# A change to a kernel

A Trainium2 kernel in raw Bass. Each change is traced through the code before it is run; then its result is given, and at the end why.

## The inputs

The reference program's inputs, by name, type and shape:

~~~text
dense_ctx: float32 [2048, 16]
ids: int32 [2048, 32]
tbl_0: float32 [125000, 32]
tbl_1: float32 [1000, 32]
tbl_2: float32 [1000, 32]
tbl_3: float32 [12500, 32]
tbl_4: float32 [1000, 32]
tbl_5: float32 [1000, 32]
tbl_6: float32 [1250, 32]
tbl_7: float32 [1250, 32]
tbl_8: float32 [1250, 32]
tbl_9: float32 [125000, 32]
tbl_10: float32 [12500, 32]
tbl_11: float32 [125000, 32]
tbl_12: float32 [12500, 32]
tbl_13: float32 [12500, 32]
tbl_14: float32 [1250, 32]
tbl_15: float32 [1250, 32]
tbl_16: float32 [1000, 32]
tbl_17: float32 [125000, 32]
tbl_18: float32 [125000, 32]
tbl_19: float32 [12500, 32]
tbl_20: float32 [1250, 32]
tbl_21: float32 [1250, 32]
tbl_22: float32 [1000, 32]
tbl_23: float32 [1250, 32]
tbl_24: float32 [125000, 32]
tbl_25: float32 [125000, 32]
tbl_26: float32 [12500, 32]
tbl_27: float32 [1250, 32]
tbl_28: float32 [1000, 32]
tbl_29: float32 [1250, 32]
tbl_30: float32 [1000, 32]
tbl_31: float32 [1000, 32]
W_top1: float32 [145, 512]
b_top1: float32 [512]
W_top2: float32 [512, 256]
b_top2: float32 [256]
W_top3: float32 [256, 1]
L0_rec_W0: float32 [128, 1024]
L0_rec_b0: float32 [128]
L0_rec_W1: float32 [128, 2048]
L0_rec_b1: float32 [128]
L0_rec_W2: float32 [1, 2048]
L0_rec_b2: float32 [1]
~~~

## The kernel

This version passes the check below.

~~~python
import concourse.bass as bass
from concourse import mybir
from contextlib import ExitStack
def build(nc, dense_ctx, ids, tables, W_top1, b_top1, W_top2, b_top2, W_top3,
          W0, b0, W1, b1, W2, b2, out):
    f32 = mybir.dt.float32
    f32r = mybir.dt.float32r
    i32 = mybir.dt.int32
    ALU = mybir.AluOpType
    ACT = mybir.ActivationFunctionType
    AX = mybir.AxisListType
    BATCH, F = ids.shape
    D = tables[0].shape[1]
    ND = dense_ctx.shape[1]
    O = W0.shape[0]
    H = O // 2
    P = 128
    NBLK = BATCH // P
    DS = 8
    SPB = D // DS
    NSUP = NBLK * SPB
    W = DS * P
    HW = W // 2
    QW = W // 4
    OFF = (0, 0, F // 2, F // 2)
    FAR = (3, 7, 11, 15)
    NX, NH = 4, 4
    TURN = 4
    T1, T2 = W_top1.shape[1], W_top2.shape[1]
    M1, M2 = T1 // P, T2 // P
    L1 = [(i, t) for i in range(NX) for t in range(NH)]
    L0 = [0, None, 1, 2, 3]
    N0, N1 = len(L0), len(L1)
    STEP = N1 + N0
    PLAIN, CUT = 0, 1
    CUTS = (1, 4, 7, 10, 13, 19)
    FOLD = N1 + L0.index(None)
    KIND = [CUT if p in CUTS or p == FOLD else PLAIN for p in range(STEP)]
    RING = [4, 4]
    NRAW = 2
    assert all(SPB * KIND.count(k) % RING[k] == 0 for k in (PLAIN, CUT))
    assert SPB * KIND.count(CUT) % NRAW == 0
    GRP = 2
    PE_IN, DVE_IN, HI_IN = 4, 6, 6
    AFTER = {PE_IN: [0], PE_IN + 1: [1]}
    def runs(n, f):
        start = 0
        for p in range(1, n + 1):
            if p == n or any(b != a + 1 for a, b in zip(f(p - 1), f(p))):
                yield start, p - start
                start = p
    def x_row(i, p):
        b, r = divmod(p, 32)
        return (r + OFF[b] + (FAR[b] if i is None else i)) % F
    def PIECES(t):
        k = TURN * t
        return [(0, k, P - 16), (P - 16, P - 16 + k, 16 - k), (P - k, 0, k)]
    NPIECES = 3 * (NH - 1)
    NARR = 1 + 3 + sum(1 for i in L0 if i is not None for b in range(4) for _ in
                       runs(32, lambda r: (x_row(i, 32 * b + r), x_row(None, 32 * b + r)))) \
        + sum(1 for i, t in L1 for _ in runs(P, lambda p: (x_row(i, p), (p + TURN * t) % H)))
    ctx = ExitStack()
    with ctx:
        def sb(name, shape, dt=f32):
            return ctx.enter_context(nc.sbuf_tensor(name, shape, dt))
        def ps(name, shape):
            return ctx.enter_context(nc.psum_tensor(name, shape, f32))
        def sem(name):
            return ctx.enter_context(nc.semaphore(name))
        ids_all = sb("ids_all", [P, NBLK * F], i32)
        ids_cur = sb("ids_cur", [P, F], i32)
        dense_all = sb("dense_all", [P, NBLK * ND])
        e_gather = sb("e_gather", [P, F * D])
        e_work = sb("e_work", [P, D, P])
        dense_work = sb("dense_work", [P, 32])
        xs = sb("xs", [P, 2, NX, W])
        y_arr = sb("y_arr", [P, W])
        xm = sb("xm", [P, W])
        xq = sb("xq", [P, 4, QW])
        hs = sb("hs", [P, 2, NH, W])
        plain = sb("plain", [P, RING[PLAIN], W])
        raw = sb("raw", [P, NRAW, W])
        high = sb("high", [P, RING[CUT], W], f32r)
        low = sb("low", [P, RING[CUT], W], f32r)
        direct = sb("direct", [P, W])
        dsum = sb("dsum", [P, 2, P])
        z1h = sb("z1h", [P, HW])
        v2 = sb("v2", [P, QW])
        r2 = sb("r2", [P, QW])
        acc2 = sb("acc2", [P, QW])
        zs = sb("zs", [P, BATCH])
        zsx = sb("zsx", [64, BATCH])
        NPL, NCU = KIND.count(PLAIN), KIND.count(CUT)
        w_plain = sb("w_plain", [P, NPL, O])
        w_high = sb("w_high", [P, NCU, O], f32r)
        w_low = sb("w_low", [P, NCU, O], f32r)
        w2q = sb("w2q", [P, 2, P])
        wt1a = sb("wt1a", [P, T1])
        wt1b = sb("wt1b", [64, T1])
        wt2 = sb("wt2", [P, M1, T2])
        wt3 = sb("wt3", [P, M2])
        b0c = sb("b0c", [P, 1])
        b1c = sb("b1c", [P, 1])
        b2c = sb("b2c", [4, 1])
        bt1 = sb("bt1", [P, M1])
        bt2 = sb("bt2", [P, M2])
        ident = sb("ident", [P, P])
        sel4 = sb("sel4", [P, 4])
        stage = hs[:, :, :, :].rearrange("p a b c -> p (a b c)")
        w0s = stage[:, 0:F * F]
        w1s = stage[:, F * F:F * F + H * F]
        w1p = stage[:, F * F + H * F:F * F + 2 * H * F]
        w0p = stage[:, F * F + 2 * H * F:F * F + 2 * H * F + N0 * P]
        h1 = stage[:, 0:M1 * HW].rearrange("p (m c) -> p m c", m=M1)
        h2 = stage[:, M1 * HW:(M1 + M2) * HW].rearrange("p (m c) -> p m c", m=M2)
        y = stage[0:1, (M1 + M2) * HW:(M1 + M2) * HW + BATCH]
        Z0 = ps("Z0", [P, W])
        Z1 = ps("Z1", [P, W])
        TP = ps("TP", [P, 2 * HW])
        G = ps("G", [P, HW])
        S = ps("S", [P, HW])
        ids_in = sem("ids_in")
        w_in = sem("w_in")
        small_in = sem("small_in")
        const_ready = sem("const_ready")
        pool_step = sem("pool_step")
        gathered = sem("gathered")
        pool_held = sem("pool_held")
        sp_held = sem("sp_held")
        e_ready = sem("e_ready")
        w_arranged = sem("w_arranged")
        w_turned = sem("w_turned")
        w_cut = sem("w_cut")
        w_ready = sem("w_ready")
        t_done = sem("t_done")
        t_evac = sem("t_evac")
        dense_ready = sem("dense_ready")
        plain_done = sem("plain_done")
        raw_done = sem("raw_done")
        high_done = sem("high_done")
        low_done = sem("low_done")
        used = [sem("plain_used"), sem("cut_used")]
        h_ready = sem("h_ready")
        d0_ready = sem("d0_ready")
        y_in = sem("y_in")
        x_in = [None] + [sem(f"x_in{i}") for i in range(1, NX)]
        h_in = [sem("h_in0"), sem("h_in1")]
        z1h_ready = sem("z1h_ready")
        d1_ready = sem("d1_ready")
        summed = sem("summed")
        zs_low = sem("zs_low")
        zs_high = sem("zs_high")
        g_done = sem("g_done")
        v_done = sem("v_done")
        s_done = sem("s_done")
        r_ready = sem("r_ready")
        r_free = sem("r_free")
        zs_ready = sem("zs_ready")
        top1_done = sem("top1_done")
        h1_ready = sem("h1_ready")
        top2_done = sem("top2_done")
        h2_ready = sem("h2_ready")
        top3_done = sem("top3_done")
        y_ready = sem("y_ready")
        y_out = sem("y_out")
        def count(kind, n, s, last, p):
            return n * (SPB * KIND.count(kind)) + fixed(kind, s, last, p)
        def fixed(kind, s, last, p):
            l0 = KIND[N1:].count(kind)
            return 2 * l0 + s * KIND.count(kind) + KIND[:p].count(kind) \
                - (l0 if last and s == SPB - 1 else 0)
        def window(s, last, into):
            yield from ((s, p) for p in range(into, STEP if more(s, last) else N1))
            if not (last and s == SPB - 1):
                yield from ((s + 1, p) for p in range(into))
        def more(s, last):
            return not (last and s + 2 >= SPB)
        block = ctx.enter_context(nc.Block())
        @block.sync
        def _(sp):
            sp.dma_start(ids_all[:, :].rearrange("p (n f) -> p n f", f=F),
                         ids.rearrange("(n p) f -> p n f", p=P)).then_inc(ids_in, 16)
            sp.dma_start(w0s, W0).then_inc(w_in, 16)
            sp.dma_start(w1s[0:H, :], W1[H:O, :]).then_inc(w_in, 16)
            sp.dma_start(w1s[H:O, :], W1[0:H, :]).then_inc(w_in, 16)
            loads = [
                (dense_all[:, :].rearrange("p (n f) -> p n f", f=ND),
                 dense_ctx.rearrange("(n p) f -> p n f", p=P)),
                (b0c[:, :], b0.rearrange("(p a) -> p a", a=1)),
                (b1c[0:H, :], b1[H:O].rearrange("(p a) -> p a", a=1)),
                (b1c[H:O, :], b1[0:H].rearrange("(p a) -> p a", a=1)),
                (b2c[:, :], b2.rearrange("(p a) -> p a", a=1).to_broadcast([4, 1])),
                (wt1a[0:H, :], W_top1[H:2 * H, :]),
                (wt1a[H:O, :], W_top1[0:H, :]),
                (wt2[:, :, :], W_top2.rearrange("(k p) n -> p k n", p=P)),
                (wt3[:, :], W_top3.rearrange("(k p) a -> p (k a)", p=P)),
                (bt1[:, :], b_top1.rearrange("(k p) -> p k", p=P)),
                (bt2[:, :], b_top2.rearrange("(k p) -> p k", p=P)),
            ]
            for dst, src in loads:
                sp.dma_start(dst, src, allow_slow_non_contiguous=dst.shape[-1] < 8)\
                    .then_inc(small_in, 16)
            sp.wait_ge(const_ready, 3)
            w2v = W2.rearrange("a (h m) -> (a h) m", m=F)
            for q in range(4):
                half, c = divmod(q, 2)
                for at, n in runs(F, lambda r: (x_row(0, 32 * q + r),)):
                    m = x_row(0, 32 * q + at)
                    sp.dma_start(w2q[half * H:(half + 1) * H, c, 32 * q + at:32 * q + at + n],
                                 w2v[:, m:m + n]).then_inc(small_in, 16)
            sp.dma_start(wt1b[0:ND, :], W_top1[2 * H + 1:2 * H + 1 + ND, :]).then_inc(small_in, 16)
            sp.dma_start(wt1b[32:36, :], W_top1[2 * H:2 * H + 1, :].to_broadcast([4, T1])).then_inc(small_in, 16)
            def wait(semaphore, value):
                sp.wait_ge(semaphore, value)
                sp.sem_inc(sp_held, 1)
            def spread_x(slot, m, y_used, x_used):
                x0 = xs[:, slot, 0, :]
                wait(t_evac, m * GRP + GRP)
                y_used()
                for b in range(4):
                    src = 64 * (b // 2) + FAR[b]
                    sp.dma_start(y_arr[32 * b:32 * b + 32, :], x0[src:src + 32, :]).then_inc(y_in, 16)
                for half in range(2):
                    sp.dma_start(xm[64 * half:64 * half + 64, :], x0[64 - 64 * half:128 - 64 * half, :])\
                        .then_inc(y_in, 16)
                for i in range(1, NX):
                    x_used(i)
                    for b in range(4):
                        src = 64 * (b // 2) + i
                        sp.dma_start(xs[32 * b:32 * b + 32, slot, i, :], x0[src:src + 32, :])\
                            .then_inc(x_in[i], 16)
            def spread_h(slot, m):
                wait(h_ready, m * 2 + 2)
                for t in range(1, NH):
                    for dst, src, n in PIECES(t):
                        sp.dma_start(hs[dst:dst + n, slot, t, :], hs[src:src + n, slot, 0, :])\
                            .then_inc(h_in[slot], 16)
            for m in range(2):
                def y_used():
                    if m:
                        sp.wait_ge(plain_done, KIND[N1:].count(PLAIN))
                        sp.wait_ge(raw_done, KIND[N1:].count(CUT))
                spread_x(m, m, y_used, lambda i: None)
                spread_h(m, m)
            def one_block(n, last):
                for s in range(SPB):
                    if not more(s, last):
                        continue
                    def products(p):
                        wait(plain_done, count(PLAIN, n, s, last, p))
                        wait(raw_done, count(CUT, n, s, last, p))
                    spread_x(s % 2, n * SPB + (s + 2), lambda: products(0),
                             lambda i: products(NH * (i + 1)))
                    spread_h(s % 2, n * SPB + (s + 2))
            with sp.Fori(0, NBLK - 1) as n:
                one_block(n, False)
            one_block(NBLK - 1, True)
            sp.wait_ge(y_ready, BATCH // HW)
            sp.dma_start(out.rearrange("b a -> a b"), y).then_inc(y_out, 16)
            sp.wait_ge(y_out, 16)
        NSMALL = (13 + 6) * 16
        READY = 4
        @block.gpsimd
        def _(pool):
            pool.sem_inc(r_free, 1)
            def held():
                pool.sem_inc(pool_held, 1)
            def gather(m, fields):
                held()
                for f in fields:
                    nc.gpsimd.indirect_dma_start(
                        e_gather[:, f * D:(f + 1) * D], None, tables[f],
                        bass.IndirectOffsetOnAxis(ids_cur[:, f:f + 1], 0)).then_inc(gathered, 16)
                pool.wait_ge(gathered, m * (16 * F) + 16 * (fields[-1] + 1))
            nc.gpsimd.memset(wt1b[:, :], 0.0).then_inc(const_ready, 1)
            nc.gpsimd.memset(w2q[:, :, :], 0.0).then_inc(const_ready, 1)
            nc.gpsimd.memset(dense_work[:, :], 0.0).then_inc(const_ready, 1)
            pool.wait_ge(ids_in, 16)
            nc.gpsimd.tensor_copy(ids_cur[:, :], ids_all[:, 0:F]).then_inc(pool_step, 1)
            pool.wait_ge(pool_step, 1)
            gather(0, range(F))
            nc.gpsimd.memset(ident[:, :], 0.0).then_inc(pool_step, 1)
            pool.wait_ge(pool_step, 2)
            nc.gpsimd.affine_select(out=ident[:, :], in_=ident[:, :], compare_op=ALU.not_equal,
                                    fill=1.0, base=0, pattern=[[-1, P]], channel_multiplier=1)\
                .then_inc(const_ready, 1)
            nc.gpsimd.memset(zsx[:, :], 0.0).then_inc(const_ready, 1)
            nc.gpsimd.memset(sel4[:, :], 0.0).then_inc(pool_step, 1)
            pool.wait_ge(pool_step, 3)
            for q in range(4):
                nc.gpsimd.memset(sel4[32 * q:32 * q + 32, q:q + 1], 1.0).then_inc(const_ready, 1)
            eg = e_gather[:, :].rearrange("p (f d) -> p d f", d=D)
            def arrange(m):
                for half, first, to in ((0, 0, 0), (1, F // 2, 0), (1, 0, F // 2)):
                    n = F - first if half == 0 else F // 2
                    dst = e_work[:, :, 64 * half:64 * half + 64].rearrange("p d (b r) -> p d b r", b=2)
                    src = eg[:, :, first:first + n].unsqueeze(2).to_broadcast([P, D, 2, n])
                    nc.gpsimd.tensor_copy(dst[:, :, :, to:to + n], src).then_inc(e_ready, 1)
                nc.gpsimd.tensor_copy(dense_work[:, 0:ND], dense_all[:, bass.ds(m * ND, ND)])\
                    .then_inc(e_ready, 1)
                pool.wait_ge(e_ready, m * READY + READY)
            def fetch_ids(m, at):
                nc.gpsimd.tensor_copy(ids_cur[:, :], ids_all[:, bass.ds(m * F, F)])\
                    .then_inc(pool_step, 1)
                at += 1
                pool.wait_ge(pool_step, at)
                return at
            pool.wait_ge(const_ready, 9)
            pool.wait_ge(small_in, NSMALL)
            arrange(0)
            at = fetch_ids(1, 3)
            gather(1, range(F))
            BEGUN = at
            lo, hi = slice(0, H), slice(H, O)
            def add_direct(rows, count, slot, m, s):
                dst, src = zs[rows, bass.ds(m * P, P)], dsum[rows, slot, :]
                held()
                if s == 0:
                    nc.gpsimd.tensor_copy(dst, src).then_inc(count, 1)
                else:
                    nc.gpsimd.tensor_tensor(dst, dst, src, ALU.add).then_inc(count, 1)
                pool.wait_ge(count, m * SPB + (s + 1))
            def add_both(n, s, last):
                pool.wait_ge(summed, n * SPB + (s + 3))
                add_direct(lo, zs_low, s % 2, n, s)
                if more(s, last):
                    add_direct(hi, zs_high, s % 2, n + (s + 2) // SPB, (s + 2) % SPB)
            def add_layer2(n, s):
                rows = slice(32, 36)
                pool.wait_ge(r_ready, n * SPB + (s + 1))
                if s == 0:
                    held()
                    nc.gpsimd.tensor_copy(acc2[rows, :], r2[rows, :]).then_inc(r_free, 1)
                else:
                    nc.gpsimd.tensor_tensor(acc2[rows, :], acc2[rows, :], r2[rows, :], ALU.add)\
                        .then_inc(r_free, 1)
                pool.wait_ge(r_free, n * SPB + (1 + s + 1))
                if s == SPB - 1:
                    held()
                    nc.gpsimd.tensor_tensor(zsx[rows, bass.ds(n * P, P)], acc2[rows, 0:P],
                                            acc2[rows, P:2 * P], ALU.add).then_inc(zs_ready, 1)
                    pool.wait_ge(zs_ready, n + 1)
            BLOCK = 1
            SPREAD = {1: range(0, 8), 2: range(8, 20), 3: range(20, F)}
            def one_block(n, at, copy, fetch, last):
                for s in range(SPB):
                    if s == 1 and copy:
                        pool.wait_ge(t_done, n * (SPB * GRP) + SPB * GRP)
                        held()
                        arrange(n + 1)
                    if s == 1 and fetch:
                        at = fetch_ids(n + 2, at)
                    if fetch and s in SPREAD:
                        gather(n + 2, SPREAD[s])
                    add_both(n, s, last)
                    add_layer2(n, s)
                return at
            for g in range(2):
                pool.wait_ge(summed, g + 1)
                add_direct(hi, zs_high, g, 0, g)
            with pool.Fori(0, NBLK - 2) as n:
                one_block(n, n * BLOCK + BEGUN, True, True, False)
            at = one_block(NBLK - 2, (NBLK - 2) * BLOCK + BEGUN, True, False, False)
            one_block(NBLK - 1, at, False, False, True)
        @block.scalar
        def _(act):
            def evac_t(slot, q, gi, n_dense):
                act.wait_ge(t_done, gi + (q + 1))
                if q == 0 and n_dense is not None:
                    nc.scalar.activation(zsx[0:ND, bass.ds(n_dense * P, P)],
                                         S[32:32 + ND, QW:QW + P], ACT.Copy).then_inc(dense_ready, 1)
                for c in range(2):
                    rows = slice(32 * (2 * q + c), 32 * (2 * q + c) + 32)
                    nc.scalar.activation(xq[rows, slot, :],
                                         TP[rows, q * HW + c * QW:q * HW + (c + 1) * QW], ACT.Copy)
                half = slice(q * HW, (q + 1) * HW)
                nc.scalar.activation(xs[:, slot % 2, 0, half], TP[:, half], ACT.Copy)\
                    .then_inc(t_evac, 1)
            def evac_z0(slot, g, tiles, sums):
                act.wait_ge(used[KIND[-1]], tiles + RING[KIND[-1]])
                for part in range(2):
                    nc.scalar.activation(hs[part * H:(part + 1) * H, slot, 0, :], Z0[0:H, :], ACT.Relu,
                                         bias=b0c[0:H, :]).then_inc(h_ready, 1)
                if sums is not None:
                    act.wait_ge(summed, sums)
                nc.scalar.activation(direct[H:O, :], Z0[H:O, :], ACT.Relu,
                                     bias=b0c[H:O, :]).then_inc(d0_ready, 1)
            def high_part(n_before, fix):
                act.wait_ge(raw_done, n_before + (fix + 1))
                act.wait_ge(used[CUT], n_before + (fix + 1))
                nc.scalar.activation(high[:, fix % RING[CUT], :], raw[:, fix % NRAW, :], ACT.Copy)\
                    .then_inc(high_done, 1)
            def high_parts(n, last, tiles):
                for s, p in tiles:
                    if KIND[p] == CUT:
                        high_part(n * (SPB * KIND.count(CUT)), fixed(CUT, s, last, p))
            act.sem_inc(z1h_ready, 1)
            act.wait_ge(small_in, NSMALL)
            act.wait_ge(const_ready, 9)
            l0 = [KIND[N1:].count(k) for k in (PLAIN, CUT)]
            for g in range(2):
                for q in range(GRP):
                    evac_t(g, q, g * GRP, 0 if g == 0 else None)
                for c in range(l0[CUT]):
                    high_part(0, g * l0[CUT] + c)
                evac_z0(g, g, (g + 1) * l0[KIND[-1]], 1 if g else None)
            high_parts(0, False, [(0, p) for p in range(HI_IN)])
            def one_block(n, last):
                for s in range(SPB):
                    g = n * SPB + s
                    tiles = list(window(s, last, HI_IN))
                    lead = HI_IN - PE_IN
                    for p in range(PE_IN, N1):
                        if tiles and (more(s, last) or p + lead < N1):
                            high_parts(n, last, [tiles.pop(0)])
                        for q in AFTER.get(p, []) if more(s, last) else []:
                            if q == 0:
                                for kind, done in ((PLAIN, plain_done), (CUT, raw_done)):
                                    act.wait_ge(done, count(kind, n, s, last, NH))
                            evac_t((s + 2) % 4, q, n * (SPB * GRP) + (s + 2) * GRP,
                                   n + 1 if s + 2 == SPB else None)
                    act.wait_ge(used[KIND[N1 - 1]],
                                count(KIND[N1 - 1], n, s, last, N1) + RING[KIND[N1 - 1]])
                    act.wait_ge(summed, n * SPB + (s + 2))
                    nc.scalar.activation(direct[0:H, :], Z1[0:H, :], ACT.Relu,
                                         bias=b1c[0:H, :]).then_inc(d1_ready, 1)
                    for half in range(2):
                        last_half = nc.scalar.activation(
                            z1h[half * H:(half + 1) * H, :], Z1[H:O, half * HW:(half + 1) * HW],
                            ACT.Relu, bias=b1c[H:O, :])
                    last_half.then_inc(z1h_ready, 1)
                    high_parts(n, last, tiles[:-lead] if more(s, last) else [])
                    if more(s, last):
                        evac_z0(s % 2, n * SPB + (s + 2), count(KIND[-1], n, s, last, STEP),
                                n * SPB + (s + 2))
                        tiles = tiles[-lead:]
                    high_parts(n, last, tiles)
                    act.wait_ge(s_done, g + 1)
                    act.wait_ge(r_free, g + 1)
                    nc.scalar.activation(r2[32:36, :], S[0:4, 0:QW], ACT.Relu,
                                         bias=b2c[:, :]).then_inc(r_ready, 1)
            with act.Fori(0, NBLK - 1) as n:
                one_block(n, False)
            one_block(NBLK - 1, True)
            with act.Fori(0, BATCH // HW) as c:
                for m in range(M1):
                    act.wait_ge(top1_done, c * M1 + (m + 1))
                    src = (Z0, Z1)[m // 2][:, m % 2 * HW:(m % 2 + 1) * HW]
                    nc.scalar.activation(h1[:, m, :], src, ACT.Relu, bias=bt1[:, m:m + 1])\
                        .then_inc(h1_ready, 1)
                for m in range(M2):
                    act.wait_ge(top2_done, c * M2 + (m + 1))
                    nc.scalar.activation(h2[:, m, :], TP[:, m * HW:(m + 1) * HW], ACT.Relu,
                                         bias=bt2[:, m:m + 1]).then_inc(h2_ready, 1)
                act.wait_ge(top3_done, c + 1)
                nc.scalar.activation(y[:, bass.ds(c * HW, HW)], G[0:1, :], ACT.Copy).then_inc(y_ready, 1)
        @block.vector
        def _(dve):
            dve.wait_ge(w_in, 3 * 16)
            narranged = 0
            nc.vector.memset(w0p, 0.0).then_inc(w_arranged, 1)
            dve.wait_ge(w_arranged, 1)
            narranged += 1
            def diagonal(w, a, b, n):
                at = a * F + b
                return w[:, at:at + (F + 1) * (n - 1) + 1:F + 1]
            for t, i in enumerate(L0):
                if i is None:
                    pieces = [(32 * b, F // 2, 0, F // 2) for b in range(3)]
                else:
                    pieces = [(p, n, x_row(i, p), x_row(None, p)) for b in range(4) for p, n in
                              ((32 * b + p, n) for p, n in
                               runs(32, lambda r: (x_row(i, 32 * b + r), x_row(None, 32 * b + r))))]
                for p, n, a, b in pieces:
                    dst = w0p[:, t * P + p:t * P + p + n]
                    if a == b:
                        nc.vector.tensor_copy(dst, diagonal(w0s, a, b, n)).then_inc(w_arranged, 1)
                    else:
                        nc.vector.tensor_tensor(dst, diagonal(w0s, a, b, n), diagonal(w0s, b, a, n),
                                                ALU.add).then_inc(w_arranged, 1)
            for tile, (i, t) in enumerate(L1):
                for p, n in runs(P, lambda p: (x_row(i, p), (p + TURN * t) % H)):
                    nc.vector.tensor_copy(w1p[:, tile * P + p:tile * P + p + n],
                                          diagonal(w1s, (p + TURN * t) % H, x_row(i, p), n))\
                        .then_inc(w_arranged, 1)
            dve.wait_ge(w_turned, 2)
            turned = [(Z1, TP)[p // 8][:, p % 8 * O:(p % 8 + 1) * O] for p in range(N1)] \
                + [Z0[:, t * O:(t + 1) * O] for t in range(N0)]
            at = [0, 0]
            parts = []
            for kind, src in zip(KIND, turned):
                if kind == PLAIN:
                    nc.vector.tensor_copy(w_plain[:, at[PLAIN], :], src).then_inc(w_ready, 1)
                else:
                    nc.vector.tensor_copy(w_high[:, at[CUT], :], src).then_inc(w_cut, 1)
                    parts.append(src)
                at[kind] += 1
            dve.wait_ge(w_cut, NCU)
            for k, src in enumerate(parts):
                nc.vector.tensor_tensor(w_low[:, k, :], src, w_high[:, k, :].bitcast(f32),
                                        ALU.subtract).then_inc(w_ready, 1)
            dve.wait_ge(w_ready, NPL + NCU)
            fold = KIND[:FOLD].count(CUT)
            nc.vector.tensor_copy(w_high[32:64, fold, :], w_low[32:64, fold, :].bitcast(f32))\
                .then_inc(w_ready, 1)
            waiting = []
            def low_part():
                for n_before, fix, fold in waiting:
                    dve.wait_ge(high_done, n_before + (fix + 1))
                    rows = slice(64, P) if fold else slice(0, P)
                    part = high[rows, fix % RING[CUT], :]
                    dst = part if fold else low[:, fix % RING[CUT], :]
                    nc.vector.tensor_tensor(dst, raw[rows, fix % NRAW, :], part.bitcast(f32),
                                            ALU.subtract).then_inc(low_done, 1)
                waiting.clear()
            def product(kind, n_before, fix, in0, in1, fold=False):
                if kind == PLAIN:
                    dve.wait_ge(used[PLAIN], n_before + (fix + 1))
                    nc.vector.tensor_tensor(plain[:, fix % RING[PLAIN], :], in0, in1, ALU.mult)\
                        .then_inc(plain_done, 1)
                    low_part()
                else:
                    nc.vector.tensor_tensor(raw[:, fix % NRAW, :], in0, in1, ALU.mult)\
                        .then_inc(raw_done, 1)
                    low_part()
                    waiting.append((n_before, fix, fold))
            def layer0(slot, t, n_before, fix, m):
                i = L0[t]
                if t == 0:
                    dve.wait_ge(y_in, m * (16 * 6) + 16 * 6)
                elif i is not None:
                    dve.wait_ge(x_in[i], m * (16 * 4) + 16 * 4)
                product(KIND[N1 + t], n_before, fix, xs[:, slot, i or 0, :],
                        xm[:, :] if i is None else y_arr[:, :], i is None)
            def sum_direct(rows, slot):
                nc.vector.tensor_reduce(dsum[rows, slot, :],
                                        direct[rows, :].rearrange("p (d b) -> p b d", b=P),
                                        AX.X, ALU.add).then_inc(summed, 1)
            def tiles_of(n, last, tiles):
                for s, p in tiles:
                    n_before, fix = n * (SPB * KIND.count(KIND[p])), fixed(KIND[p], s, last, p)
                    if p >= N1:
                        layer0(s % 2, p - N1, n_before, fix, n * SPB + (s + 2))
                        continue
                    if p == 0:
                        per = 16 * NPIECES
                        dve.wait_ge(h_in[s % 2], n * (per * SPB // 2) + per * (s // 2 + 1))
                    i, t = L1[p]
                    product(KIND[p], n_before, fix, xs[:, s % 2, i, :], hs[:, s % 2, t, :])
            for g in range(2):
                for t in range(N0):
                    kind = KIND[N1 + t]
                    layer0(g, t, 0, g * KIND[N1:].count(kind) + KIND[N1:N1 + t].count(kind), g)
                dve.wait_ge(d0_ready, g + 1)
                sum_direct(slice(H, O), g)
            tiles_of(0, False, [(0, p) for p in range(DVE_IN)])
            low_part()
            def one_block(n, last):
                for s in range(SPB):
                    tiles_of(n, last, window(s, last, DVE_IN))
                    low_part()
                    dve.wait_ge(g_done, n * SPB + (s + 1))
                    nc.vector.tensor_tensor(v2[:, :], G[:, 0:QW], xq[:, s, :], ALU.mult)\
                        .then_inc(v_done, 1)
                    dve.wait_ge(d1_ready, n * SPB + (s + 1))
                    if more(s, last):
                        dve.wait_ge(d0_ready, n * SPB + (s + 3))
                        dve.wait_ge(zs_high, n * SPB + (s + 1))
                        sum_direct(slice(0, O), s % 2)
                    else:
                        dve.wait_ge(zs_low, n * SPB + (s - 1))
                        sum_direct(slice(0, H), s % 2)
            with dve.Fori(0, NBLK - 1) as n:
                one_block(n, False)
            one_block(NBLK - 1, True)
        @block.tensor
        def _(pe):
            for kind in (PLAIN, CUT):
                pe.sem_inc(used[kind], RING[kind])
            pe.wait_ge(const_ready, 9)
            pe.wait_ge(w_arranged, NARR)
            for t in range(N0):
                last = nc.tensor.transpose(Z0[:, t * O:(t + 1) * O], w0p[:, t * P:(t + 1) * P],
                                           ident[:, :])
            last.then_inc(w_turned, 1)
            for t in range(N1):
                bank = (Z1, TP)[t // 8]
                last = nc.tensor.transpose(bank[:, t % 8 * O:(t % 8 + 1) * O], w1p[:, t * P:(t + 1) * P],
                                           ident[:, :])
            last.then_inc(w_turned, 1)
            def turn(s, q):
                if s == 0 and q == 0:
                    nc.tensor.matmul(S[32:64, QW:QW + P], dense_work[:, :], ident[:, :],
                                     start=True, stop=True)
                for e in range(4):
                    last = nc.tensor.transpose(TP[:, q * HW + e * P:q * HW + (e + 1) * P],
                                               e_work[:, DS * s + 4 * q + e, :], ident[:, :])
                last.then_inc(t_done, 1)
            def tile(n_before, fix, p):
                Z, first, end = (Z1, 0, N1) if p < N1 else (Z0, N1, STEP)
                kind = KIND[p]
                w = KIND[:p].count(kind)
                slot = fix % RING[kind]
                if kind == PLAIN:
                    passes = [(w_plain, plain, plain_done)]
                elif p == FOLD:
                    passes = [(w_high, high, low_done)]
                else:
                    passes = [(w_high, high, high_done), (w_low, high, None), (w_high, low, low_done)]
                for k, (wt, features, done) in enumerate(passes):
                    if done is not None:
                        pe.wait_ge(done, n_before + (fix + 1))
                    for b in range(2):
                        cols = slice(b * HW, (b + 1) * HW)
                        last = nc.tensor.matmul(Z[:, cols], wt[:, w, :], features[:, slot, cols],
                                                start=(p == first and k == 0),
                                                stop=(p == end - 1 and k == len(passes) - 1))
                last.then_inc(used[kind], 1)
            pe.wait_ge(w_ready, NPL + NCU + 1)
            pe.wait_ge(e_ready, READY)
            for g in range(2):
                for q in range(GRP):
                    if g:
                        pe.wait_ge(t_evac, q + 1)
                    turn(g, q)
                if g:
                    pe.wait_ge(d0_ready, g)
                for t in range(N0):
                    kind = KIND[N1 + t]
                    tile(0, g * KIND[N1:].count(kind) + KIND[N1:N1 + t].count(kind), N1 + t)
            def layer2_products(n, s):
                pe.wait_ge(z1h_ready, n * SPB + (s + 2))
                for c in range(2):
                    last = nc.tensor.matmul(G[:, 0:QW], w2q[:, c, :], z1h[:, c * QW:(c + 1) * QW],
                                            start=(c == 0), stop=(c == 1))
                last.then_inc(g_done, 1)
            def tile_of(n, s, last, p):
                if p == 0:
                    pe.wait_ge(z1h_ready, n * SPB + (s + 1))
                if p == N1:
                    pe.wait_ge(d0_ready, n * SPB + (s + 2))
                tile(n * (SPB * KIND.count(KIND[p])), fixed(KIND[p], s, last, p), p)
            for p in range(PE_IN):
                tile_of(0, 0, False, p)
            def one_block(n, last):
                for s in range(SPB):
                    after = (s, N1 + 1) if more(s, last) else (s + 1, 1)
                    for here, p in window(s, last, PE_IN):
                        tile_of(n, here, last, p)
                        for q in AFTER.get(p, []) if here == s and more(s, last) else []:
                            if q == 0 and s + 2 == SPB:
                                pe.wait_ge(e_ready, n * READY + 2 * READY)
                            pe.wait_ge(t_evac, n * (SPB * GRP) + (s + 1) * GRP + (q + 1))
                            turn((s + 2) % SPB, q)
                        if (here, p) == after:
                            layer2_products(n, s)
                    if last and s == SPB - 1:
                        layer2_products(n, s)
                    pe.wait_ge(v_done, n * SPB + (s + 1))
                    nc.tensor.matmul(S[0:4, 0:QW], sel4[:, :], v2[:, :], start=True, stop=True)\
                        .then_inc(s_done, 1)
            with pe.Fori(0, NBLK - 1) as n:
                one_block(n, False)
            one_block(NBLK - 1, True)
            pe.wait_ge(zs_ready, NBLK)
            pe.wait_ge(zs_low, NSUP)
            pe.wait_ge(zs_high, NSUP)
            pe.wait_ge(dense_ready, NBLK)
            pe.wait_ge(z1h_ready, NSUP + 1)
            with pe.Fori(0, BATCH // HW) as c:
                for m in range(M1):
                    dst = (Z0, Z1)[m // 2][:, m % 2 * HW:(m % 2 + 1) * HW]
                    nc.tensor.matmul(dst, wt1a[:, m * P:(m + 1) * P], zs[:, bass.ds(c * HW, HW)],
                                     start=True, stop=False)
                    nc.tensor.matmul(dst, wt1b[:, m * P:(m + 1) * P], zsx[:, bass.ds(c * HW, HW)],
                                     start=False, stop=True).then_inc(top1_done, 1)
                for k in range(M1):
                    pe.wait_ge(h1_ready, c * M1 + (k + 1))
                    for m in range(M2):
                        last = nc.tensor.matmul(TP[:, m * HW:(m + 1) * HW], wt2[:, k, m * P:(m + 1) * P],
                                                h1[:, k, :], start=(k == 0), stop=(k == M1 - 1))
                        if k == M1 - 1:
                            last.then_inc(top2_done, 1)
                for k in range(M2):
                    pe.wait_ge(h2_ready, c * M2 + (k + 1))
                    last = nc.tensor.matmul(G[0:1, :], wt3[:, k:k + 1], h2[:, k, :],
                                            start=(k == 0), stop=(k == M2 - 1))
                last.then_inc(top3_done, 1)
_INS = (["dense_ctx", "ids"] + [f"tbl_{f}" for f in range(32)]
        + ["W_top1", "b_top1", "W_top2", "b_top2", "W_top3"]
        + [f"L0_rec_{w}" for w in ("W0", "b0", "W1", "b1", "W2", "b2")])
def kernel(**inputs):
    import numpy as _np
    import concourse.bacc as _bacc
    from concourse import mybir as _mybir
    from concourse.bass_utils import run_bass_kernel_spmd as _run
    nc = _bacc.Bacc("TRN2", target_bir_lowering=False, num_devices=1)
    arrays, aps = {}, {}
    for name in _INS:
        a = _np.ascontiguousarray(inputs[name])
        arrays[f"in_{name}"] = a
        aps[name] = nc.dram_tensor(f"in_{name}", a.shape, _mybir.dt.from_np(a.dtype), kind="ExternalInput").ap()
    batch = inputs["ids"].shape[0]
    out = nc.dram_tensor("out_y", (batch, 1), _mybir.dt.float32, kind="ExternalOutput").ap()
    build(nc, aps["dense_ctx"], aps["ids"], [aps[f"tbl_{f}"] for f in range(32)],
          *[aps[name] for name in _INS[34:]], out)
    r = _run(nc, [arrays], core_ids=[0])
    return r.results[0]["out_y"]
~~~

## The check

Each version is built for the chip and then run in the instruction-level simulator with its race detector on. The run must end, and the outputs must be finite and agree with the reference within bounds. A version can fail by a data race, a semaphore race, a deadlock, NaN or inf, wrong values, a read of memory that it has not written, or a refusal by the build. The simulator fills memory that was never written with NaN and refuses most reads of bytes that still belong to an earlier tile.

## Change 1, to the kernel above

~~~diff
--- before.py
+++ after.py
@@ -33,7 +33,7 @@
     N0, N1 = len(L0), len(L1)
     STEP = N1 + N0
     PLAIN, CUT = 0, 1
-    CUTS = (1, 4, 7, 10, 13, 19)
+    CUTS = (1, 3, 6, 9, 12, 15)
     FOLD = N1 + L0.index(None)
     KIND = [CUT if p in CUTS or p == FOLD else PLAIN for p in range(STEP)]
     RING = [4, 4]
@@ -120,9 +120,12 @@
         G = ps("G", [P, HW])
         S = ps("S", [P, HW])
         ids_in = sem("ids_in")
+        dense_in = sem("dense_in")
         w_in = sem("w_in")
         small_in = sem("small_in")
         const_ready = sem("const_ready")
+        ident_ready = sem("ident_ready")
+        cleared = sem("cleared")
         pool_step = sem("pool_step")
         gathered = sem("gathered")
         pool_held = sem("pool_held")
@@ -175,17 +178,23 @@
                 yield from ((s + 1, p) for p in range(into))
         def more(s, last):
             return not (last and s + 2 >= SPB)
+        def arrangement(sup):
+            src = e_gather[:, :].rearrange("p (f d) -> p d f", d=D)[:, sup * DS:(sup + 1) * DS, :]
+            dst = e_work[:, sup * DS:(sup + 1) * DS, :].rearrange("p d (h b r) -> p d h b r", h=2, b=2)
+            for half, first, to, n in ((0, 0, 0, F), (1, F // 2, 0, F // 2), (1, 0, F // 2, F // 2)):
+                yield (dst[:, :, half, :, to:to + n],
+                       src[:, :, first:first + n].unsqueeze(2).to_broadcast([P, DS, 2, n]))
         block = ctx.enter_context(nc.Block())
         @block.sync
         def _(sp):
             sp.dma_start(ids_all[:, :].rearrange("p (n f) -> p n f", f=F),
                          ids.rearrange("(n p) f -> p n f", p=P)).then_inc(ids_in, 16)
+            sp.dma_start(dense_all[:, :].rearrange("p (n f) -> p n f", f=ND),
+                         dense_ctx.rearrange("(n p) f -> p n f", p=P)).then_inc(dense_in, 16)
             sp.dma_start(w0s, W0).then_inc(w_in, 16)
             sp.dma_start(w1s[0:H, :], W1[H:O, :]).then_inc(w_in, 16)
             sp.dma_start(w1s[H:O, :], W1[0:H, :]).then_inc(w_in, 16)
             loads = [
-                (dense_all[:, :].rearrange("p (n f) -> p n f", f=ND),
-                 dense_ctx.rearrange("(n p) f -> p n f", p=P)),
                 (b0c[:, :], b0.rearrange("(p a) -> p a", a=1)),
                 (b1c[0:H, :], b1[H:O].rearrange("(p a) -> p a", a=1)),
                 (b1c[H:O, :], b1[0:H].rearrange("(p a) -> p a", a=1)),
@@ -213,34 +222,36 @@
             def wait(semaphore, value):
                 sp.wait_ge(semaphore, value)
                 sp.sem_inc(sp_held, 1)
-            def spread_x(slot, m, y_used, x_used):
+            def spread_y(slot, m, used):
                 x0 = xs[:, slot, 0, :]
                 wait(t_evac, m * GRP + GRP)
-                y_used()
+                used()
                 for b in range(4):
                     src = 64 * (b // 2) + FAR[b]
                     sp.dma_start(y_arr[32 * b:32 * b + 32, :], x0[src:src + 32, :]).then_inc(y_in, 16)
                 for half in range(2):
                     sp.dma_start(xm[64 * half:64 * half + 64, :], x0[64 - 64 * half:128 - 64 * half, :])\
                         .then_inc(y_in, 16)
+            def spread_x(slot, m, used):
+                wait(t_evac, m * GRP + GRP)
                 for i in range(1, NX):
-                    x_used(i)
+                    used(i)
                     for b in range(4):
                         src = 64 * (b // 2) + i
-                        sp.dma_start(xs[32 * b:32 * b + 32, slot, i, :], x0[src:src + 32, :])\
-                            .then_inc(x_in[i], 16)
+                        sp.dma_start(xs[32 * b:32 * b + 32, slot, i, :],
+                                     xs[src:src + 32, slot, 0, :]).then_inc(x_in[i], 16)
             def spread_h(slot, m):
                 wait(h_ready, m * 2 + 2)
                 for t in range(1, NH):
                     for dst, src, n in PIECES(t):
                         sp.dma_start(hs[dst:dst + n, slot, t, :], hs[src:src + n, slot, 0, :])\
                             .then_inc(h_in[slot], 16)
+            spread_y(0, 0, lambda: None)
+            spread_x(0, 0, lambda i: None)
+            spread_x(1, 1, lambda i: None)
+            l0 = [KIND[N1:].count(k) for k in (PLAIN, CUT)]
+            spread_y(1, 1, lambda: (sp.wait_ge(plain_done, l0[PLAIN]), sp.wait_ge(raw_done, l0[CUT])))
             for m in range(2):
-                def y_used():
-                    if m:
-                        sp.wait_ge(plain_done, KIND[N1:].count(PLAIN))
-                        sp.wait_ge(raw_done, KIND[N1:].count(CUT))
-                spread_x(m, m, y_used, lambda i: None)
                 spread_h(m, m)
             def one_block(n, last):
                 for s in range(SPB):
@@ -249,8 +260,8 @@
                     def products(p):
                         wait(plain_done, count(PLAIN, n, s, last, p))
                         wait(raw_done, count(CUT, n, s, last, p))
-                    spread_x(s % 2, n * SPB + (s + 2), lambda: products(0),
-                             lambda i: products(NH * (i + 1)))
+                    spread_y(s % 2, n * SPB + (s + 2), lambda: products(0))
+                    spread_x(s % 2, n * SPB + (s + 2), lambda i: products(NH * (i + 1)))
                     spread_h(s % 2, n * SPB + (s + 2))
             with sp.Fori(0, NBLK - 1) as n:
                 one_block(n, False)
@@ -258,8 +269,8 @@
             sp.wait_ge(y_ready, BATCH // HW)
             sp.dma_start(out.rearrange("b a -> a b"), y).then_inc(y_out, 16)
             sp.wait_ge(y_out, 16)
-        NSMALL = (13 + 6) * 16
-        READY = 4
+        NSMALL = (12 + 6) * 16
+        READY = 3 * SPB + 1
         @block.gpsimd
         def _(pool):
             pool.sem_inc(r_free, 1)
@@ -275,27 +286,19 @@
             nc.gpsimd.memset(wt1b[:, :], 0.0).then_inc(const_ready, 1)
             nc.gpsimd.memset(w2q[:, :, :], 0.0).then_inc(const_ready, 1)
             nc.gpsimd.memset(dense_work[:, :], 0.0).then_inc(const_ready, 1)
+            nc.gpsimd.memset(ident[:, :], 0.0).then_inc(pool_step, 1)
+            pool.wait_ge(pool_step, 1)
+            nc.gpsimd.affine_select(out=ident[:, :], in_=ident[:, :], compare_op=ALU.not_equal,
+                                    fill=1.0, base=0, pattern=[[-1, P]], channel_multiplier=1)\
+                .then_inc(ident_ready, 1)
             pool.wait_ge(ids_in, 16)
             nc.gpsimd.tensor_copy(ids_cur[:, :], ids_all[:, 0:F]).then_inc(pool_step, 1)
-            pool.wait_ge(pool_step, 1)
+            pool.wait_ge(pool_step, 2)
             gather(0, range(F))
-            nc.gpsimd.memset(ident[:, :], 0.0).then_inc(pool_step, 1)
-            pool.wait_ge(pool_step, 2)
-            nc.gpsimd.affine_select(out=ident[:, :], in_=ident[:, :], compare_op=ALU.not_equal,
-                                    fill=1.0, base=0, pattern=[[-1, P]], channel_multiplier=1)\
-                .then_inc(const_ready, 1)
-            nc.gpsimd.memset(zsx[:, :], 0.0).then_inc(const_ready, 1)
-            nc.gpsimd.memset(sel4[:, :], 0.0).then_inc(pool_step, 1)
-            pool.wait_ge(pool_step, 3)
-            for q in range(4):
-                nc.gpsimd.memset(sel4[32 * q:32 * q + 32, q:q + 1], 1.0).then_inc(const_ready, 1)
-            eg = e_gather[:, :].rearrange("p (f d) -> p d f", d=D)
             def arrange(m):
-                for half, first, to in ((0, 0, 0), (1, F // 2, 0), (1, 0, F // 2)):
-                    n = F - first if half == 0 else F // 2
-                    dst = e_work[:, :, 64 * half:64 * half + 64].rearrange("p d (b r) -> p d b r", b=2)
-                    src = eg[:, :, first:first + n].unsqueeze(2).to_broadcast([P, D, 2, n])
-                    nc.gpsimd.tensor_copy(dst[:, :, :, to:to + n], src).then_inc(e_ready, 1)
+                for sup in range(SPB):
+                    for dst, src in arrangement(sup):
+                        nc.gpsimd.tensor_copy(dst, src).then_inc(e_ready, 1)
                 nc.gpsimd.tensor_copy(dense_work[:, 0:ND], dense_all[:, bass.ds(m * ND, ND)])\
                     .then_inc(e_ready, 1)
                 pool.wait_ge(e_ready, m * READY + READY)
@@ -305,10 +308,8 @@
                 at += 1
                 pool.wait_ge(pool_step, at)
                 return at
-            pool.wait_ge(const_ready, 9)
-            pool.wait_ge(small_in, NSMALL)
-            arrange(0)
-            at = fetch_ids(1, 3)
+            at = fetch_ids(1, 2)
+            pool.wait_ge(e_ready, READY)
             gather(1, range(F))
             BEGUN = at
             lo, hi = slice(0, H), slice(H, O)
@@ -395,12 +396,16 @@
                     if KIND[p] == CUT:
                         high_part(n * (SPB * KIND.count(CUT)), fixed(CUT, s, last, p))
             act.sem_inc(z1h_ready, 1)
+            act.wait_ge(dense_in, 16)
+            act.wait_ge(const_ready, 3)
+            nc.scalar.activation(dense_work[:, 0:ND], dense_all[:, 0:ND], ACT.Copy).then_inc(e_ready, 1)
             act.wait_ge(small_in, NSMALL)
-            act.wait_ge(const_ready, 9)
+            act.wait_ge(cleared, 6)
             l0 = [KIND[N1:].count(k) for k in (PLAIN, CUT)]
             for g in range(2):
                 for q in range(GRP):
                     evac_t(g, q, g * GRP, 0 if g == 0 else None)
+            for g in range(2):
                 for c in range(l0[CUT]):
                     high_part(0, g * l0[CUT] + c)
                 evac_z0(g, g, (g + 1) * l0[KIND[-1]], 1 if g else None)
@@ -456,6 +461,11 @@
                 nc.scalar.activation(y[:, bass.ds(c * HW, HW)], G[0:1, :], ACT.Copy).then_inc(y_ready, 1)
         @block.vector
         def _(dve):
+            nc.vector.memset(zsx[:, :], 0.0).then_inc(cleared, 1)
+            nc.vector.memset(sel4[:, :], 0.0).then_inc(cleared, 1)
+            dve.wait_ge(cleared, 2)
+            for q in range(4):
+                nc.vector.memset(sel4[32 * q:32 * q + 32, q:q + 1], 1.0).then_inc(cleared, 1)
             dve.wait_ge(w_in, 3 * 16)
             narranged = 0
             nc.vector.memset(w0p, 0.0).then_inc(w_arranged, 1)
@@ -503,6 +513,11 @@
             fold = KIND[:FOLD].count(CUT)
             nc.vector.tensor_copy(w_high[32:64, fold, :], w_low[32:64, fold, :].bitcast(f32))\
                 .then_inc(w_ready, 1)
+            dve.wait_ge(gathered, 16 * F)
+            dve.wait_ge(e_ready, 1)
+            for sup in range(SPB):
+                for dst, src in arrangement(sup):
+                    nc.vector.tensor_copy(dst, src).then_inc(e_ready, 1)
             waiting = []
             def low_part():
                 for n_before, fix, fold in waiting:
@@ -577,7 +592,7 @@
         def _(pe):
             for kind in (PLAIN, CUT):
                 pe.sem_inc(used[kind], RING[kind])
-            pe.wait_ge(const_ready, 9)
+            pe.wait_ge(ident_ready, 1)
             pe.wait_ge(w_arranged, NARR)
             for t in range(N0):
                 last = nc.tensor.transpose(Z0[:, t * O:(t + 1) * O], w0p[:, t * P:(t + 1) * P],
@@ -617,12 +632,15 @@
                                                 stop=(p == end - 1 and k == len(passes) - 1))
                 last.then_inc(used[kind], 1)
             pe.wait_ge(w_ready, NPL + NCU + 1)
-            pe.wait_ge(e_ready, READY)
             for g in range(2):
+                pe.wait_ge(e_ready, 1 + 3 * (g + 1))
                 for q in range(GRP):
                     if g:
                         pe.wait_ge(t_evac, q + 1)
                     turn(g, q)
+            pe.wait_ge(small_in, NSMALL)
+            pe.wait_ge(cleared, 6)
+            for g in range(2):
                 if g:
                     pe.wait_ge(d0_ready, g)
                 for t in range(N0):
@@ -662,12 +680,13 @@
             with pe.Fori(0, NBLK - 1) as n:
                 one_block(n, False)
             one_block(NBLK - 1, True)
-            pe.wait_ge(zs_ready, NBLK)
-            pe.wait_ge(zs_low, NSUP)
-            pe.wait_ge(zs_high, NSUP)
-            pe.wait_ge(dense_ready, NBLK)
             pe.wait_ge(z1h_ready, NSUP + 1)
             with pe.Fori(0, BATCH // HW) as c:
+                per = HW // P
+                pe.wait_ge(zs_ready, c * per + per)
+                pe.wait_ge(zs_low, c * (per * SPB) + per * SPB)
+                pe.wait_ge(zs_high, c * (per * SPB) + per * SPB)
+                pe.wait_ge(dense_ready, c * per + per)
                 for m in range(M1):
                     dst = (Z0, Z1)[m // 2][:, m % 2 * HW:(m % 2 + 1) * HW]
                     nc.tensor.matmul(dst, wt1a[:, m * P:(m + 1) * P], zs[:, bass.ds(c * HW, HW)],
~~~

### Trace

1. The diff, hunk by hunk.
- `CUTS` becomes (1,3,6,9,12,15): `KIND`, the rings `plain`, `raw`, `high`, `low`, and the split weights.
- New semaphores `dense_in`, `ident_ready`, `cleared`; new generator `arrangement(sup)` over `e_gather` and `e_work`.
- SP: `dense_all` loads on `dense_in`; `spread_x` is split into `spread_y` (`y_arr`, `xm`, `y_in`) and `spread_x` (`xs`, `x_in`); the prologue order changes.
- `NSMALL` is 18*16; `READY` is 3*SPB+1.
- Pool: the identity moves early; `zsx`, `sel4` and the first arrangement leave Pool.
- ACT: fills the first `dense_work`; both `evac_t` groups come before the first high parts.
- DVE: clears `zsx` and `sel4`, and makes the first arrangement.
- PE: waits split; all prologue turns come before the tiles; top-layer waits are per chunk.

2. CUTS. N1 = 16, N0 = 5, STEP = 21, FOLD = 17. CUT positions are 1,3,6,9,12,15,17: seven again, with 14 PLAIN. SPB = D // DS = 4: 56 % 4, 28 % 4 and 28 % 2 are all zero, and the assertions hold. Layer 0 now has 4 PLAIN and 1 CUT (before: 3 and 2).

3. Tile 15 is now CUT and ends Z1. Does its low part ever come too late? DVE flushes it inside the product of tile 16, after the `y_in` wait for s+2. That DMA needs `t_evac` for s+2 and `products(0)`, both earlier than tile 15's completion. In the last block's s = 2 the next product is (3,0), and in s = 3 the trailing `low_part()` flushes it. ACT pops tiles 6..17 over p = 4..15 where `more` holds, and 6..15 otherwise, so `high` for 15 precedes the `used[CUT]` wait before `direct[0:H]`. No cycle.

4. Next, the seven tiles `tiles[:-lead]` after z1h: 18,19,20 and (s+1) 0..3. High part (s+1,3) now runs before `evac_z0`. It needs the CUT tile four back, (s,12), finished, and `raw_done` for its own product. The DVE products up to there need PLAIN slots freed through (s,18). PE reaches (s,18) after `layer2_products`, whose `z1h_ready` ACT has already raised. Closed.

5. Constants. `pool_step`: ident memset 1, ids copy 2, `fetch_ids(1, 2)` gives 3 = BEGUN. `const_ready` reaches 3, and its remaining waits ask for 3. `cleared`: 2, then four more, 6. `small_in`: ten entries in `loads`, the w2q runs and two `wt1b` loads; one transfer was removed and NSMALL fell by 16. These agree.

6. `e_ready`. ACT adds 1; DVE does `dve.wait_ge(e_ready, 1)` before adding 12. So value 1 can come only from ACT, and PE's 4 and 7 name DVE's third and sixth copies. Pool waits for 13 before `gather(1, ...)`, so `gathered` cannot pass 16*F ahead of DVE's wait, and `e_gather` is not overwritten early. Pool's later read of `dense_all` follows ACT's increment, itself after `dense_in`. `dense_work` is memset before `const_ready` 3. Each tensor_copy view has partition plus three free dims in SBUF. Closed.

7. Prologue turns. PE's g = 1 turns wait `t_evac` q+1 before rewriting a TP half, and ACT evacuates them without needing any layer-0 product. So `t_evac` can reach 4 while DVE has done no product at all. This matters for SP.

8. SP prologue now:
`spread_y(0, 0, lambda: None)`
`spread_x(0, 0, lambda i: None)`
`spread_x(1, 1, lambda i: None)`
then `spread_y(1, 1, ...)` with waits `plain_done` 4 and `raw_done` 1.
`spread_y(1,1)` is protected: g = 0 reads of `y_arr` and `xm` are counted. What protects `spread_x(1,1)`? Its only wait is `wait(t_evac, m * GRP + GRP)`, t_evac >= 4. Data regions differ: slot 0 and slot 1 of `xs`, so no overwrite arises there.

9. Do the two transfers share a semaphore? Yes: `x_in = [None] + [sem(f"x_in{i}") ...]` is per i, not per slot. Each call adds four DMAs times 16 = 64 to each of x_in[1..3]. DVE for m = 0 asks `dve.wait_ge(x_in[i], m * (16 * 4) + 16 * 4)`, that is 64. With eight DMAs of 16 outstanding on x_in[1], 64 can be reached by, for example, three from m = 0 and one from m = 1, or by partial counts from several.

10. Does anything order m = 0's completions, or DVE's wait at 64, before m = 1's increments? In the earlier code `spread_x(1,...)` ran `y_used()`, waiting for all g = 0 products, which lie after DVE's waits on x_in. That gate now sits in `spread_y(1,1)`, issued after `spread_x(1,1)`. From step 7, t_evac = 4 implies nothing about x_in. Both sets leave from SP, but the Trainium skill's DMA page says completion is not FIFO per issuing engine and warns that two in-flight DMAs sharing one semaphore can satisfy the first one's wait early; it asks for one semaphore per in-flight slot. So the wait for 64 can be met by different increments, and nothing closes the question.

11. Is this met in steady state too? There `spread_x` uses `products(NH * (i + 1))`: the next round's x_in increments come after the products before p = 8, 12, 16 of the following superblock, and DVE's layer-0 waits for the earlier round precede those in its order. That case closes. `h_in` has one semaphore per slot, so back-to-back `spread_h(0,0)` and `spread_h(1,1)` do not mix.

12. Remaining places. The top-layer waits per chunk have one incrementing engine each (Pool for zs counts, ACT for dense), so thresholds c*per+per name fixed chunks. `h1` reuses `stage`; DVE's last `hs` reads precede the final `v_done` that PE waited on, and `top1_done` follows. PE's reads of `sel4` and `zsx` and ACT's write of `zsx` wait `cleared` 6; Pool's zsx write follows ACT's `r_ready`. Closed.

13. Weighing. The one open place is x_in[1..3] in the prologue: the m = 0 and m = 1 increments are unordered with each other and with DVE's wait for 64. A premature wait would also allow a read of `xs[:, 0, i, :]` before its rows land, but the cause is the shared count, and the unordered increments exist on every schedule. The forecast is a semaphore race there, before any wrong output.

Verdict before the run: it fails with a semaphore race (chance of passing: 9 in 100).

### Result

The version failed with a semaphore race.

~~~text
SemaphoreRace: SP (I-100) increments semaphore 128:x_in1 from 64 to 80 and is not ordered after DVE (I-1868)'s wait for it >= 64, which can be met by SP (I-86) (incremented it to 16), SP (I-87) (incremented it to 32), SP (I-88) (incremented it to 48), SP (I-89) (incremented it to 64) and also by SP (I-87) (incremented it to 32), SP (I-88) (incremented it to 48), SP (I-89) (incremented it to 64) and this update: on hardware the wait may pass after either.
~~~

## Trying a fix

Steps 9 and 10 found this: SP I-86 to I-89 are `spread_x(0, 0, ...)` on `x_in1`, I-100 opens `spread_x(1, 1, ...)`, and DVE I-1868 waits for 64. A repair can give each slot its own count for all three `i`; waiting for the products of g = 0 would undo the early spread.

~~~diff
--- before.py
+++ after.py
@@ -147,5 +147,5 @@
         d0_ready = sem("d0_ready")
         y_in = sem("y_in")
-        x_in = [None] + [sem(f"x_in{i}") for i in range(1, NX)]
+        x_in = [[None] + [sem(f"x_in{i}_{slot}") for i in range(1, NX)] for slot in range(2)]
         h_in = [sem("h_in0"), sem("h_in1")]
         z1h_ready = sem("z1h_ready")
@@ -240,5 +240,5 @@
                         src = 64 * (b // 2) + i
                         sp.dma_start(xs[32 * b:32 * b + 32, slot, i, :],
-                                     xs[src:src + 32, slot, 0, :]).then_inc(x_in[i], 16)
+                                     xs[src:src + 32, slot, 0, :]).then_inc(x_in[slot][i], 16)
             def spread_h(slot, m):
                 wait(h_ready, m * 2 + 2)
@@ -540,10 +540,10 @@
                     low_part()
                     waiting.append((n_before, fix, fold))
-            def layer0(slot, t, n_before, fix, m):
+            def layer0(slot, t, n_before, fix, m, x_count):
                 i = L0[t]
                 if t == 0:
                     dve.wait_ge(y_in, m * (16 * 6) + 16 * 6)
                 elif i is not None:
-                    dve.wait_ge(x_in[i], m * (16 * 4) + 16 * 4)
+                    dve.wait_ge(x_in[slot][i], x_count)
                 product(KIND[N1 + t], n_before, fix, xs[:, slot, i or 0, :],
                         xm[:, :] if i is None else y_arr[:, :], i is None)
@@ -556,5 +556,6 @@
                     n_before, fix = n * (SPB * KIND.count(KIND[p])), fixed(KIND[p], s, last, p)
                     if p >= N1:
-                        layer0(s % 2, p - N1, n_before, fix, n * SPB + (s + 2))
+                        layer0(s % 2, p - N1, n_before, fix, n * SPB + (s + 2),
+                               n * (64 * SPB // 2) + 64 * ((s + 2) // 2 + 1))
                         continue
                     if p == 0:
@@ -566,5 +567,5 @@
                 for t in range(N0):
                     kind = KIND[N1 + t]
-                    layer0(g, t, 0, g * KIND[N1:].count(kind) + KIND[N1:N1 + t].count(kind), g)
+                    layer0(g, t, 0, g * KIND[N1:].count(kind) + KIND[N1:N1 + t].count(kind), g, 64)
                 dve.wait_ge(d0_ready, g + 1)
                 sum_direct(slice(H, O), g)
~~~

Each slot's first wait for 64 now counts only its own four DMAs. The next transfer on that slot follows product waits that come after the earlier DVE wait. The new counts are 128 for m = 2 and 3, then 192 for m = 4 and 5, and rise by 128 per block. Three more semaphores fit in the 256 on the core, of which some are reserved. The main risk is a fault in the other moved prologue waits that the first stop hid. Chance of passing: 88 in 100.

The patched version passed the check.

The run confirms that separate counts per slot end the reported race, and that no fault the check can see lay behind it. The passing check is the simulator's; the patched version was not run on a chip. The patch cures the fault without adding a wait: both early spreads stay back to back, at the price of three semaphores. No second place needed the same mend, since `h_in` is already per slot and `spread_y(1, 1, ...)` keeps its gate.

## Why change 1 failed

For a wait for at least a count of equal DMA increments that may still be in flight, a further such increment that the wait did not count is safe only when it is ordered after the wait or after the increments that were counted. The Trainium skill's DMA page denies the second for two DMAs in flight from one issuing engine. Before the change, `y_used()` supplied the first: its product counts lie behind DVE's waits. A chip could let DVE read rows of `xs[:, 0, i, :]` that have not landed.

The trace in hindsight. Steps 7 to 10 decided it and hold. Step 7 supplied the link that `t_evac` can reach 4 before any product. Step 9 named "three from m = 0 and one from m = 1", the mix that the message reports. The result settles the doubt left open in step 10. The patched version leaves the places closed in steps 2 to 6 and 12 as they were, and its pass agrees with those closings; step 11's ordering by product counts now protects each slot's own count. The early read mentioned in step 13 was not reported separately; the split semaphores remove it too.

To carry over. When DMA rounds are moved ahead of the wait that separated them, check for each semaphore whether two rounds can be in flight before the consumer's first wait has passed; if so, give each in-flight slot its own semaphore, or order the later round after that wait or after the increments that the wait counts.
